# Token embedding, causal attention, product-key table lookup and second causal attention

A Trainium2 kernel in raw Bass, and a series of changes to it. Each change is traced through the code, then its result is given.

For each batch ScalarE, TensorE and VectorE walk the same `plan` over tiles of 128 tokens. `front(t)` runs the first attention over embedded rows, then scores the tile against product keys and prepares the second attention's queries. A choice picks TOPK table rows per head on VectorE, indirect gathers bring them into the four slots of `G`, and `combine_at` weighs each head's rows into `kv`, whose key and value halves feed the second attention in `back(t)`. The building of the next tile's rows and the later choices are interleaved with the heads of an attention. Counted semaphores order the engines, among them `s_max`, `s_exp` and `s_pt` inside an attention, `s_row`, `s_g` and `s_comb` along the gather path, and `s_ks` and `s_vs` for reuse of `kv`.

## The inputs

The reference program's inputs, by name, type and shape:

~~~text
x: int32 [2, 2048]
L0_tok_a_n: float32 [50257, 64]
L0_tok_b_n: float32 [50257, 64]
L0_tok_rule_transform: float32 [100, 64, 64]
L0_tok_token_rules: int32 [50257]
L0_tok_proj_w: float32 [64, 64]
L0_tok_proj_b: float32 [64]
L0_attn_key_matrices: float32 [8, 64, 64]
L0_attn_query_matrices: float32 [8, 64, 64]
L0_attn_value_in_matrices: float32 [8, 64, 64]
L0_attn_value_out_matrices: float32 [8, 64, 64]
L0_ffn_Wq_pk: float32 [64, 512]
L0_ffn_pk_keys: float32 [2, 64, 8, 32]
L0_ffn_Wq: float32 [64, 512]
L0_ffn_keys_table: float32 [32768, 64]
L0_ffn_values_table: float32 [32768, 64]
L0_ffn_Wo: float32 [512, 64]
~~~

## The kernel

This version passes the check below. Parts that the changes do not touch are left out, as marked.

~~~python
import math
from contextlib import ExitStack
import numpy as np
import concourse.bass as bass
from concourse import mybir
F32 = mybir.dt.float32
BF16 = mybir.dt.bfloat16
I32 = mybir.dt.int32
U32 = mybir.dt.uint32
ALU = mybir.AluOpType
ACT = mybir.ActivationFunctionType
AX = mybir.AxisListType.X
P = 128
BANK = 512
BLK = BANK // P
EPS = 1e-5
LOWEST = -3.0e38
TOPK = 16
RSQRT_SEED = 0x5F3759DF
ROUND = 1.5 * 2.0**23
def two_pi_parts():
    c1 = np.float32(6.28125)
    c2 = np.float32(np.floor((2 * math.pi - float(c1)) * 2.0**26) / 2.0**26)
    c3 = np.float32(2 * math.pi - float(c1) - float(c2))
    return float(c1), float(c2), float(c3)
def staircase():
    runs, at = [], 0
    for a in range(TOPK):
        n = TOPK // (a + 1)
        if runs and runs[-1][2] == n:
            runs[-1][1] += 1
        else:
            runs.append([a, 1, n, at])
        at += n
    return runs, at
def lm_block(nc, x, a_n, b_n, rule_transform, token_rules, proj_w, proj_b, key_m, query_m, vin_m,
             vout_m, wq_pk, pk_keys, wq, keys_table, values_table, wo, out):
    NB, S = x.shape
    T = S // P
    VOCAB, D = a_n.shape
    H = key_m.shape[0]
    PAIRS = H // 2
    NRULES = rule_transform.shape[0]
    RC = NRULES // 2
    MG = 5
    RG = RC // MG
    NKEYS = pk_keys.shape[1]
    ROWS = keys_table.shape[0]
    HROWS = ROWS // H
    NP = 2 * H
    RUNS, NC = staircase()
    SLOTS = 4
    EQH = 2
    LEAD = 3
    RING = LEAD + 1
    GT = 4
    CODE = 2 * ROWS
    assert CODE * NC < 2**24
    RS = RG // 5
    assert H == 8 and RG == 5 * RS and H // EQH == 4
    assert D == 64 and NKEYS == D and NRULES % (2 * MG) == 0
    kv_table = nc.dram_tensor("kv_table", [ROWS, 2 * D], F32, kind="Internal").ap()
    plan = [("embed", 0), ("rows", 0)]
    def plan_front(t):
        if t < T:
            if (t + 1) % GT == 0 and t + 1 < T:
                plan.append(("embed", (t + 1) // GT))
            plan.append(("front", t))
    for t in range(LEAD):
        plan_front(t)
        plan.append(("choice", t))
    for t in range(T):
        if t:
            plan.append(("back", t - 1))
        plan_front(t + LEAD)
    plan.append(("back", T - 1))
    chosen_in_back = lambda t: t + LEAD if t + LEAD < T else None
    heads_at = {}
    for t in range(T):
        if t == 0:
            places = [("front", LEAD - 1, h) for h in (1, 3, 5, 7)] + [("front", LEAD, h) for h in (1, 3, 5, 7)]
        elif t + LEAD < T:
            places = [("back", t - 1, h) for h in (2, 3, 5, 7)] + [("front", t + LEAD, h) for h in (0, 3, 6, 7)]
        elif t < T - 1:
            places = [("back", t - 1, h) for h in range(H)]
        else:
            places = [("back", t - 1, h) for h in (1, 3, 5, 7)] + [("back", t, h) for h in (3, 3, 5, 5)]
        for h in range(H):
            heads_at.setdefault(places[h], []).append((t, h))
    order = [(1 if what == "front" else 2, t) for what, t in plan if what in ("front", "back")]
    n_chunks = lambda t: (t + BLK) // BLK
    first_chunk, first_head, CHUNKS = {}, {}, 0
    for n, at in enumerate(order):
        first_chunk[at], first_head[at] = CHUNKS, n * H
        CHUNKS += H * n_chunks(at[1])
    with ExitStack() as ctx:
        def sb(name, shape, dt=F32):
            return ctx.enter_context(nc.sbuf_tensor(name, shape, dt))
        def sem(name):
            return ctx.enter_context(nc.semaphore(name))
# ... lines 101 to 114 left out
        A = sb("A", [P, NP * NKEYS])
# ... lines 116 to 121 left out
        half = sb("half", [P, 1])
        head_row = sb("head_row", [P, H, TOPK])
        place = sb("place", [P, NC])
        freq = sb("freq", [P, D])
# ... lines 126 to 153 left out
        G = sb("G", [P, SLOTS, TOPK, 2 * D])
# ... lines 155 to 163 left out
        bank = [ctx.enter_context(nc.psum_tensor(f"bank{i}", [P, BANK], F32)) for i in range(8)]
        SB, TB, VB, FB = bank[0:4], bank[4], bank[5:7], bank[7]
# ... lines 166 to 203 left out
                def load(dst, src):
                    sp.dma_start(dst, src).then_inc(s_wload, 16)
# ... lines 206 to 223 left out
                def step(ins):
                    steps[0] += 1
                    ins.then_inc(s_pool, 1)
                    pool.wait_ge(s_pool, steps[0])
# ... lines 228 to 293 left out
            def _(dve):
                for zero in (M1[D:P, :], A[D:P, :], Wq[D:P, :], projT[D:P, :], fT[D:P, :], q1[:], q2[:], WX1[:], WX2[:]):
                    last = nc.vector.memset(zero, 0.0)
                last.then_inc(s_cleared, 1)
                dve.wait_ge(s_cleared, 1)
                nc.vector.memset(WX1[D:D + 1, :, D:D + 1], 1.0)
                nc.vector.memset(WX2[D:D + 1, :, D:D + 1], 1.0)
                nc.vector.memset(pkD, 0.0).then_inc(s_zero, 1)
                nc.vector.memset(x1[:, :, D:D + 1], 1.0)
                nc.vector.memset(v2[:, :, :, D:D + 1], 1.0)
        def batch(b):
            with nc.Block() as block:
                @block.sync
                def _(sp):
                    x_tiles = x.rearrange("b (t p) -> b p t", p=P)
                    out_tiles = out.rearrange("b (t p) e -> b t p e", p=P)
                    with nc.allow_non_contiguous_dma(reason="one id for each partition"):
                        sp.dma_start(ids[:], x_tiles[bass.ds(b, 1), :, :].rearrange("o p t -> p (o t)")).then_inc(s_ids, 16)
                    for t in range(T):
                        sp.wait_ge(s_h, order.index((2, t)) + 1)
                        sp.dma_start(out_tiles[bass.ds(b, 1), t, :, :].rearrange("o p e -> p (o e)"),
                                     obuf[:, t % 2, :]).then_inc(s_out[t % 2], 16)
                    for n in range(2):
                        sp.wait_ge(s_out[n], 16 * T // 2)
                @block.gpsimd
                def _(pool):
                    def embedding(g):
                        if g >= 2:
                            pool.wait_ge(s_fT, GT * (g - 1))
                        for j in range(GT):
                            t = g * GT + j
                            at = bass.IndirectOffsetOnAxis(ap=ids[:, t:t + 1].bitcast(U32), axis=0)
                            e = g % 2
                            pool.indirect_dma_start(e_a[:, e, j, :], None, a_n, at).then_inc(s_emb[e], 16)
                            pool.indirect_dma_start(e_b[:, e, j, :], None, b_n, at).then_inc(s_emb[e], 16)
                            pool.indirect_dma_start(rule_i[:, e, j:j + 1], None, token_rules.unsqueeze(1), at).then_inc(s_emb[e], 16)
                    pool.wait_ge(s_ids, 16)
                    embedding(0)
# ... lines 332 to 350 left out
                    for slot in range(SLOTS):
                        pool.wait_ge(s_g[slot], 16 * TOPK * len(range(slot, T * H, SLOTS)))
                    nc.gpsimd.dma_reset(batch_sems)
                @block.scalar
                def _(act):
                    def attention(att, t):
                        g0, n0, n = first_chunk[att, t], first_head[att, t], n_chunks(t)
                        widths = [min(BLK, t + 1 - BLK * c) * P for c in range(n)]
                        total = H * n
                        def copy_probsT(k):
                            g, width = g0 + k, widths[k % n]
                            act.wait_ge(s_tr, g + 1)
                            if g >= 2:
                                act.wait_ge(s_pv, g - 1)
                            nc.scalar.copy(probsT[:, g % 2, 0:width], TB[:, 0:width]).then_inc(s_pt, 1)
                        def copy_zT(h):
                            act.wait_ge(s_pv, g0 + (h + 1) * n)
                            if n0 + h >= 2:
                                act.wait_ge(s_y, n0 + h - 1)
                            nc.scalar.copy(zT[:, h % 2, :], VB[h % 2][0:D + 1, 0:P]).then_inc(s_zTs, 1)
                        def new_keys(k):
                            if att == 2 and k < total and k % (2 * n) == 0:
                                copy_pair(t, k // (2 * n), g0 + k)
                        for k in range(min(4, total)):
                            new_keys(k)
                        for k in range(total + 2):
                            if n > 1 and 1 <= k <= total:
                                copy_probsT(k - 1)
                            if k < total:
                                h, c, g = k // n, k % n, g0 + k
                                if c == 0:
                                    beside(att, t, h)
                                    act.wait_ge(s_max, n0 + h + 1)
                                if g >= 4:
                                    act.wait_ge(s_tr, g - 3)
                                nc.scalar.activation(probs[:, g % 4, 0:widths[c]], SB[g % 4][:, 0:widths[c]], ACT.Exp,
                                                     bias=nmax[:, h:h + 1]).then_inc(s_exp, 1)
                            if n == 1 and 1 <= k <= total:
                                copy_probsT(k - 1)
                            new_keys(k + 4)
                            if k >= 2 and (k - 1) % n == 0:
                                copy_zT((k - 1) // n - 1)
                    def copy_pair(t, c, g):
                        act.wait_ge(s_comb, t * H + 2 * c + 2)
                        hs = slice(2 * c, 2 * c + 2)
                        nc.scalar.copy(k_rows[:, c * P:(c + 1) * P].rearrange("p (h f) -> p h f", f=D),
                                       kv[:, hs, 0:D]).then_inc(s_ks, 1)
                        nc.scalar.copy(v2[:, t, hs, 0:D], kv[:, hs, D:2 * D]).then_inc(s_vs, 1)
                        act.wait_ge(s_kT, t * PAIRS + c + 1)
                        nc.scalar.copy(k2T[:, c, t * P:(t + 1) * P], SB[g % 4][:, 0:P]).then_inc(s_kTs, 1)
                    def embed(g):
                        act.wait_ge(s_angle, g + 1)
                        nc.scalar.activation(trig[:, 2:4, :, :], trig[:, 2:4, :, :], ACT.Sin).then_inc(s_trig, 1)
                    def row_step(t, step):
                        done = t + 1
                        if step == 0:
                            act.wait_ge(s_fT, done)
                            nc.scalar.copy(fT[0:D, :], FB[0:D, 0:P]).then_inc(s_fTs, 1)
                        elif step == 1:
                            act.wait_ge(s_base, done)
                            if t:
                                act.wait_ge(s_mask, t * RG)
                            nc.scalar.activation(base2[:], FB[:, P:2 * P], ACT.Identity, bias=projb[:, 0:1])
                            nc.scalar.activation(rule_row[:], FB[:, 2 * P:3 * P], ACT.Identity,
                                                 bias=half[:, 0:1]).then_inc(s_bases, 1)
                        elif step == 7:
                            act.wait_ge(s_ruled, done * RG)
                            nc.scalar.copy(hT[:], FB[0:D, 0:P]).then_inc(s_hTs, 1)
                    def rows_end(t):
                        act.wait_ge(s_xT, t + 1)
                        nc.scalar.copy(x1T[:, t * P:(t + 1) * P], FB[:, 2 * P:3 * P]).then_inc(s_xTs, 1)
                    def choice_step(t, step):
                        if step == 4:
                            act.wait_ge(s_fd, t + 1)
                            w = weight[:, t % RING, :, :]
                            nc.scalar.activation(w, w, ACT.Exp).then_inc(s_fe, 1)
                    def beside(att, t, h):
                        if att == 1 and t + 1 < T:
                            row_step(t + 1, h)
                        if att == 2 and chosen_in_back(t) is not None:
                            choice_step(chosen_in_back(t), h)
                    def front(t):
                        done = t + 1
                        act.wait_ge(s_q1, done)
                        for r in range(2):
                            rows = slice(r * D, (r + 1) * D)
                            last = nc.scalar.copy(q1[rows, r:H:2, :], FB[rows, :].rearrange("p (c q) -> p c q", q=P))
                        last.then_inc(s_q1s, 1)
                        attention(1, t)
                        if t + 1 < T:
                            rows_end(t + 1)
                        act.wait_ge(s_x2T, done)
                        nc.scalar.copy(x2T[:], FB[:, 0:P]).then_inc(s_x2Ts, 1)
                        act.wait_ge(s_sim, done)
                        if t:
                            act.wait_ge(s_row, t)
                        for n in range(2):
                            last = nc.scalar.copy(work[:, n * BANK:(n + 1) * BANK], SB[n][:, :])
                        last.then_inc(s_sims, 1)
                        act.wait_ge(s_q2, done)
                        nc.scalar.mul(qT2[:, t % RING, :, :], FB[:, :].rearrange("p (c q) -> p c q", q=P),
                                      float(D) ** -0.5).then_inc(s_q2s, 1)
                    def back(t):
                        act.wait_ge(s_q2s, t + 1)
                        for r in range(2):
                            rows = slice(r * D, (r + 1) * D)
                            last = nc.scalar.copy(q2[rows, r:H:2, :], qT2[rows, t % RING, :, :])
                        last.then_inc(s_q2p, 1)
                        attention(2, t)
                    for what, t in plan:
                        if what == "embed":
                            embed(t)
                        elif what == "rows":
                            for step in range(H):
                                row_step(t, step)
                            rows_end(t)
                        elif what == "choice":
                            for step in range(H):
                                choice_step(t, step)
                        elif what == "front":
                            front(t)
                        elif what == "back":
                            back(t)
                @block.tensor
                def _(pe):
                    def attention(att, t):
                        g0, n0, n = first_chunk[att, t], first_head[att, t], n_chunks(t)
                        blocks = [min(BLK, t + 1 - BLK * c) for c in range(n)]
                        total = H * n
                        def scores(k):
# ... lines 481 to 490 left out
                            keys = slice(c * BANK, c * BANK + blocks[c] * P)
                            q = (q1 if att == 1 else q2)[:, h, :]
                            k_all = x1T[:, keys] if att == 1 else k2T[:, h // 2, keys]
                            diagonal = c == n - 1
                            last = nc.tensor.matmul(SB[g % 4][:, 0:blocks[c] * P], q, k_all, start=True, stop=not diagonal)
                            if diagonal:
                                last = nc.tensor.matmul(SB[g % 4][:, (blocks[c] - 1) * P:blocks[c] * P], ident_bf[:],
                                                        mask[:], start=False, stop=True)
                            last.then_inc(s_qk, 1)
                        def transposes(k):
                            g = g0 + k
                            pe.wait_ge(s_exp, g + 1)
                            if g >= 1:
                                pe.wait_ge(s_pt, g)
                            for j in range(blocks[k % n]):
                                last = nc.tensor.transpose(TB[:, j * P:(j + 1) * P],
                                                           probs[:, g % 4, j * P:(j + 1) * P], ident[:])
                            last.then_inc(s_tr, 1)
                        def weigh_values(k):
                            h, c, g = k // n, k % n, g0 + k
                            pe.wait_ge(s_pt, g + 1)
                            if c == 0 and n0 + h >= 2:
                                pe.wait_ge(s_acc, n0 + h - 1)
                            for j in range(blocks[c]):
                                at = c * BLK + j
                                v = x1[:, at, :] if att == 1 else v2[:, at, h, :]
                                last = nc.tensor.matmul(VB[h % 2][0:D + 1, 0:P], v, probsT[:, g % 2, j * P:(j + 1) * P],
                                                        start=at == 0, stop=at == t)
                            last.then_inc(s_pv, 1)
                        def project(h):
                            pe.wait_ge(s_zTs, n0 + h + 1)
                            nc.tensor.matmul(VB[h % 2][:, 0:D + 1], zT[:, h % 2, :], (WX1 if att == 1 else WX2)[:, h, :],
                                             start=True, stop=True).then_inc(s_y, 1)
                        for k in range(min(4, total)):
                            scores(k)
                        for k in range(total + 2):
                            values_first = n > 1 and k % n == 0
                            if values_first and k:
                                weigh_values(k - 1)
                            if k < total:
                                if k % n == 0 and att == 1 and t + 1 < T:
                                    row_step(t + 1, k // n)
                                transposes(k)
                            if k + 4 < total:
                                scores(k + 4)
                            if 1 <= k <= total and not values_first:
                                weigh_values(k - 1)
                            if k >= 2 and (k - 1) % n == 0:
                                project((k - 1) // n - 1)
                        pe.wait_ge(s_h, order.index((att, t)) + 1)
                    def row_step(t, step):
                        done = t + 1
                        if step == 0:
                            if t % GT == 0:
                                pe.wait_ge(s_four, t // GT + 1)
                            nc.tensor.transpose(FB[0:D, 0:P], e_a[:, t // GT % 2, t % GT, :], ident[:]).then_inc(s_fT, 1)
                        elif step == 1:
                            pe.wait_ge(s_fTs, done)
                            nc.tensor.matmul(FB[:, P:2 * P], projT[:], fT[:], start=True, stop=True)
                            nc.tensor.matmul(FB[:, 2 * P:3 * P], rule_of[:, t:t + 1].to_broadcast([P, P]), ident[:],
                                             start=True, stop=True).then_inc(s_base, 1)
                        elif step < 7:
                            for g in range((step - 2) * RS, (step - 1) * RS):
                                pe.wait_ge(s_mask, t * RG + g + 1)
                                for j in range(MG):
                                    c = g * MG + j
                                    last = nc.tensor.matmul(FB[0:D, 0:P], rules[:, c, :], masked[:, g % 2, j, :],
                                                            start=c == 0, stop=c == RC - 1)
                                last.then_inc(s_ruled, 1)
                        elif step == 7:
                            pe.wait_ge(s_hTs, done)
                            nc.tensor.transpose(FB[:, P:P + D], hT[:], ident[0:D, 0:D]).then_inc(s_h0, 1)
                    def rows_end(t):
                        pe.wait_ge(s_xd, t + 1)
                        nc.tensor.transpose(FB[:, 2 * P:3 * P], xd[:].rearrange("p r f -> p (r f)"), ident[:]).then_inc(s_xT, 1)
                        pe.wait_ge(s_xTs, t + 1)
                    def front(t):
                        done = t + 1
                        for c in range(PAIRS):
                            last = nc.tensor.matmul(FB[:, c * P:(c + 1) * P], M1[:, c * P:(c + 1) * P],
                                                    x1T[:, t * P:(t + 1) * P], start=True, stop=True)
                        last.then_inc(s_q1, 1)
                        pe.wait_ge(s_q1s, done)
                        attention(1, t)
                        if t + 1 < T:
                            rows_end(t + 1)
                        pe.wait_ge(s_x2, done)
                        nc.tensor.transpose(FB[:, 0:P], xd[:].rearrange("p r f -> p (r f)"), ident[:]).then_inc(s_x2T, 1)
                        pe.wait_ge(s_x2Ts, done)
                        for n in range(2):
                            last = nc.tensor.matmul(SB[n][:, :], x2T[:], A[:, n * BANK:(n + 1) * BANK], start=True, stop=True)
                        last.then_inc(s_sim, 1)
                        for c in range(PAIRS):
                            last = nc.tensor.matmul(FB[:, c * P:(c + 1) * P], Wq[:, c * P:(c + 1) * P], x2T[:],
                                                    start=True, stop=True)
                        last.then_inc(s_q2, 1)
                        pe.wait_ge(s_sims, done)
                        pe.wait_ge(s_q2s, done)
                    def back(t):
                        pe.wait_ge(s_q2p, t + 1)
                        attention(2, t)
                    for what, t in plan:
                        if what == "rows":
                            for step in range(H):
                                row_step(t, step)
                            rows_end(t)
                        elif what == "front":
                            front(t)
                        elif what == "back":
                            back(t)
                @block.vector
                def _(dve):
                    steps = [0]
                    def link(ins):
                        steps[0] += 1
                        ins.then_inc(s_dve, 1)
                        dve.wait_ge(s_dve, steps[0])
                    V = nc.vector
# ... lines 609 to 624 left out
                    def embed(g):
                        shape = [P, GT, D]
                        ang, k, sn, cs = (trig[:, n, :, :] for n in range(4))
                        link(V.tensor_tensor(ang, angular[:].unsqueeze(1).to_broadcast(shape),
                                             quotient[:, g * GT:(g + 1) * GT].unsqueeze(2).to_broadcast(shape), ALU.mult))
                        link(V.tensor_scalar(k, ang, 1.0 / (2.0 * math.pi), ROUND, ALU.mult, ALU.add))
                        link(V.tensor_scalar(k, k, ROUND, None, ALU.subtract))
                        for c in two_pi_parts():
                            link(V.scalar_tensor_tensor(ang, k, -c, ang, ALU.mult, ALU.add))
                        link(V.tensor_scalar(sn, ang, 3.1415925, -3.1415925, ALU.min, ALU.max))
                        link(V.scalar_tensor_tensor(cs, sn, -1.0, sn, ALU.mult, ALU.max))
                        V.tensor_scalar(cs, cs, -1.0, math.pi / 2, ALU.mult, ALU.add).then_inc(s_angle, 1)
                        dve.wait_ge(s_trig, g + 1)
                        dve.wait_ge(s_emb[g % 2], 16 * 3 * GT * (g // 2 + 1))
                        a, bb = e_a[:, g % 2, :, :], e_b[:, g % 2, :, :]
                        V.tensor_tensor(a, a, cs, ALU.mult)
                        link(V.tensor_tensor(bb, bb, sn, ALU.mult))
                        V.tensor_copy(rule_of[:, g * GT:(g + 1) * GT], rule_i[:, g % 2, :])
                        V.tensor_tensor(a, a, bb, ALU.add).then_inc(s_four, 1)
                    def layernorm_scale(src):
                        v, y, u = rs[:, 0:1], rs[:, 1:2], rs[:, 2:3]
                        link(V.bn_stats(stats[:], src))
                        link(V.bn_aggr(meanvar[:], stats[:]))
                        link(V.tensor_scalar(v, meanvar[:, 1:2], EPS, None, ALU.add))
                        link(V.tensor_scalar(u.bitcast(I32), v.bitcast(I32), 1, None, ALU.logical_shift_right))
                        link(V.tensor_scalar(y.bitcast(I32), u.bitcast(I32), -1.0, float(RSQRT_SEED), ALU.mult, ALU.add))
                        for _ in range(3):
                            link(V.tensor_scalar(u, y, y, v, ALU.mult, ALU.mult))
                            link(V.tensor_scalar(u, u, -0.5, 1.5, ALU.mult, ALU.add))
                            link(V.tensor_tensor(y, y, u, ALU.mult))
                    def combine_at(stage, tile, place):
                        for t, h in heads_at.get((stage, tile, place), ()):
                            n = t * H + h
                            slot = n % SLOTS
                            uses = len(range(slot, T * H, SLOTS))
                            if t:
                                dve.wait_ge(s_ks, (t - 1) * PAIRS + h // 2 + 1)
                                dve.wait_ge(s_vs, (t - 1) * PAIRS + h // 2 + 1)
                            dve.wait_ge(s_g[slot], 256 * (n // SLOTS + 1))
                            w = weight[:, t % RING, h, :]
                            acc = kv[:, h, :]
                            for r in range(TOPK):
                                if r == 0:
                                    last = V.tensor_scalar(acc, G[:, slot, 0, :], w[:, 0:1], None, ALU.mult)
                                else:
                                    link(last)
                                    last = V.scalar_tensor_tensor(acc, G[:, slot, r, :], w[:, r:r + 1], acc, ALU.mult, ALU.add)
                            last.then_inc(s_comb, 1)
                    def attention(att, t):
                        g0, n0, n = first_chunk[att, t], first_head[att, t], n_chunks(t)
                        widths = [min(BLK, t + 1 - BLK * c) * P for c in range(n)]
                        before, total = (h0[:], h1[:, t % RING, :]) if att == 1 else (h1[:, t % RING, :], obuf[:, t % 2, :])
                        def add(h):
                            dve.wait_ge(s_y, n0 + h + 1)
                            y = VB[h % 2]
                            link(V.reciprocal(rec[:, h % 2:h % 2 + 1], y[:, D:D + 1]))
                            last = V.scalar_tensor_tensor(total, y[:, 0:D], rec[:, h % 2:h % 2 + 1],
                                                          total if h else before, ALU.mult, ALU.add)
                            last.then_inc(s_acc, 1)
                            dve.wait_ge(s_acc, n0 + h + 1)
                        for h in range(H + 2):
                            if h < H:
                                for c in range(n):
                                    g = g0 + h * n + c
                                    dve.wait_ge(s_qk, g + 1)
                                    dst = nmax[:, h:h + 1] if n == 1 else mx[:, h % 2, c:c + 1]
                                    last = V.tensor_reduce(dst, SB[g % 4][:, 0:widths[c]], AX, ALU.max, negate=n == 1)
                                if n > 1:
                                    link(last)
                                    last = V.tensor_reduce(nmax[:, h:h + 1], mx[:, h % 2, 0:n], AX, ALU.max, negate=True)
                                last.then_inc(s_max, 1)
                            if att == 1 and t + 1 < T and h <= H:
                                row_step(t + 1, h)
                            if att == 2 and chosen_in_back(t) is not None and h < H:
                                choice_step(chosen_in_back(t), h)
                            combine_at("front" if att == 1 else "back", t, h)
                            if h >= 2:
                                add(h - 2)
                        nc.vector.sem_inc(s_h, 1)
                    def top8(values, largest, index, rank, n):
                        ranks = slice(rank, rank + 8)
                        for j in range(n):
                            last = V.max(largest[:, j, ranks], values[:, j, :])
                        link(last)
                        for j in range(n):
                            last = V.max_index(index[:, j, ranks], largest[:, j, ranks], values[:, j, :])
                        if rank + 8 < TOPK:
                            for j in range(n):
                                last = V.match_replace(values[:, j, :], largest[:, j, ranks], values[:, j, :], LOWEST)
                        link(last)
                    def row_step(t, step):
                        done = t + 1
                        if 1 <= step < 6:
                            dve.wait_ge(s_bases, done)
                            for g in range((step - 1) * RS, step * RS):
                                if t * RG + g >= 2:
                                    dve.wait_ge(s_ruled, t * RG + g - 1)
                                for j in range(MG):
                                    last = V.scalar_tensor_tensor(masked[:, g % 2, j, :], rule_row[:],
                                                                  2.0 * (g * MG + j), base2[:], ALU.is_equal, ALU.mult)
                                last.then_inc(s_mask, 1)
                        elif step == 8:
                            dve.wait_ge(s_h0, done)
                            link(V.tensor_copy(h0[:], FB[:, P:P + D]))
                            layernorm_scale(h0[:])
                            V.tensor_scalar(xd[:], h0[:].unsqueeze(1).to_broadcast([P, 2, D]), meanvar[:, 0:1],
                                            rs[:, 1:2], ALU.subtract, ALU.mult)
                            V.tensor_scalar(x1[:, t, 0:D], h0[:], meanvar[:, 0:1], rs[:, 1:2],
                                            ALU.subtract, ALU.mult).then_inc(s_xd, 1)
                    def front(t):
                        attention(1, t)
                        h = h1[:, t % RING, :]
                        layernorm_scale(h)
                        if t + 1 < T:
                            dve.wait_ge(s_xT, t + 2)
                        V.tensor_scalar(xd[:], h.unsqueeze(1).to_broadcast([P, 2, D]), meanvar[:, 0:1], rs[:, 1:2],
                                        ALU.subtract, ALU.mult).then_inc(s_x2, 1)
                    def choice_step(t, step):
                        done = t + 1
                        w = weight[:, t % RING, :, :]
                        if step == 0:
                            dve.wait_ge(s_sims, done)
                            top8(scores_pk, sv, si, 0, NP)
                        elif step == 1:
                            top8(scores_pk, sv, si, 8, NP)
                            s0, s1, i0, i1 = sv[:, 0:H, :], sv[:, H:NP, :], si[:, 0:H, :], si[:, H:NP, :]
                            link(V.scalar_tensor_tensor(jrow[:], i1, float(NKEYS), head_row[:], ALU.mult, ALU.add))
                            for a, rows, n, at in RUNS:
                                for dst, left, right in ((cand, s0, s1), (cand_row, i0, jrow)):
                                    if rows == 1:
                                        o, l, r = (dst[:, :, at:at + n], left[:, :, a:a + 1].to_broadcast([P, H, n]),
                                                   right[:, :, 0:n])
                                    else:
                                        shape = [P, H, rows, n]
                                        o = dst[:, :, at:at + rows * n].rearrange("p h (a b) -> p h a b", b=n)
                                        l = left[:, :, a:a + rows].unsqueeze(3).to_broadcast(shape)
                                        r = right[:, :, 0:n].unsqueeze(2).to_broadcast(shape)
                                    last = V.tensor_tensor(o, l, r, ALU.add)
                            link(last)
                            link(V.tensor_tensor(cand_row[:], cand_row[:], place[:].unsqueeze(1).to_broadcast([P, H, NC]),
                                                 ALU.add))
                        elif step == 2:
                            top8(cand, fv, fpos, 0, H)
                        elif step == 3:
                            top8(cand, fv, fpos, 8, H)
                            V.tensor_tensor(w, fv[:], fv[:, :, 0:1].to_broadcast([P, H, TOPK]), ALU.subtract).then_inc(s_fd, 1)
                            link(V.tensor_scalar(fcode[:], fpos[:], float(CODE), None, ALU.mult))
                        else:
                            hs = slice((step - 4) * EQH, (step - 3) * EQH)
                            far = work[:].rearrange("p (h r c) -> p h r c", h=EQH, c=NC)
                            shape = [P, EQH, TOPK, NC]
                            link(V.tensor_tensor(far, cand_row[:, hs, :].unsqueeze(2).to_broadcast(shape),
                                                 fcode[:, hs, :].unsqueeze(3).to_broadcast(shape), ALU.subtract))
                            link(V.tensor_reduce(fcode[:, hs, :], far, AX, ALU.min, apply_absolute_value=True))
                        if step == 7:
                            dve.wait_ge(s_fe, done)
                            link(V.tensor_reduce(wsum[:], w, AX, ALU.add))
                            link(V.reciprocal(wsum[:], wsum[:]))
                            link(V.tensor_tensor(w, w, wsum[:].unsqueeze(2).to_broadcast([P, H, TOPK]), ALU.mult))
                            V.tensor_copy(row_u[:, t % RING, :], fcode[:].rearrange("p h r -> p (h r)")).then_inc(s_row, 1)
                    def back(t):
                        if t >= 2:
                            dve.wait_ge(s_out[t % 2], 16 * (t // 2))
                        attention(2, t)
# ... lines 789 to 805 left out
_INS = ["x", "L0_tok_a_n", "L0_tok_b_n", "L0_tok_rule_transform", "L0_tok_token_rules", "L0_tok_proj_w",
# ... lines 807 to 809 left out
def kernel(**inputs):
# ... lines 811 to 816 left out
    for name in _INS:
        a = _np.ascontiguousarray(inputs[name])
        arrays[f"in_{name}"] = a
        args.append(nc.dram_tensor(f"in_{name}", a.shape, _mybir.dt.from_np(a.dtype), kind="ExternalInput").ap())
    b, s = inputs["x"].shape
    out = nc.dram_tensor("out_rows", (b, s, inputs["L0_tok_a_n"].shape[1]), _mybir.dt.float32, kind="ExternalOutput").ap()
# ... lines 823 to 826 left out
~~~

## The check

Each version is built for the chip and then run in the instruction-level simulator with its race detector on. The run must end, and the outputs must be finite and agree with the reference within bounds. A version can fail by a data race (a PSUM bank conflict among them), a semaphore race, a deadlock, NaN or inf, wrong values, a read of memory that it has not written, or a refusal by the build. The simulator fills memory that was never written with NaN and refuses most reads of bytes that still belong to an earlier tile.

## Change 1, to the kernel above

~~~diff
--- before.py
+++ after.py
@@ -661,14 +661,10 @@
                                 dve.wait_ge(s_ks, (t - 1) * PAIRS + h // 2 + 1)
                                 dve.wait_ge(s_vs, (t - 1) * PAIRS + h // 2 + 1)
                             dve.wait_ge(s_g[slot], 256 * (n // SLOTS + 1))
-                            w = weight[:, t % RING, h, :]
-                            acc = kv[:, h, :]
-                            for r in range(TOPK):
-                                if r == 0:
-                                    last = V.tensor_scalar(acc, G[:, slot, 0, :], w[:, 0:1], None, ALU.mult)
-                                else:
-                                    link(last)
-                                    last = V.scalar_tensor_tensor(acc, G[:, slot, r, :], w[:, r:r + 1], acc, ALU.mult, ALU.add)
+                            w = weight[:, t % RING, h, :].unsqueeze(2).to_broadcast([P, TOPK, 2 * D])
+                            rows = G[:, slot, :, :]
+                            link(V.tensor_tensor(rows, rows, w, ALU.mult))
+                            last = V.tensor_reduce(kv[:, h, :], rows.rearrange("p r f -> p f r"), AX, ALU.add)
                             last.then_inc(s_comb, 1)
                     def attention(att, t):
                         g0, n0, n = first_chunk[att, t], first_head[att, t], n_chunks(t)
~~~

The change replaces the chain of TOPK multiply-accumulates in `combine_at` with one in-place multiply of the `G` slot by broadcast weights and one `tensor_reduce` into `kv`. Two things are to be checked: whether the broadcast `w` and the rearranged `rows` pair each gathered row with its own weight and sum over `r` alone, and whether `G[:, slot]` is refilled only after both new instructions have finished.

`weight[:, t % RING, h, :]` holds TOPK = 16 values per partition. `unsqueeze(2)` makes it `[P, 16, 1]`, and the broadcast repeats each value over 2 * D = 128 columns, so element (r, f) of `w` is the weight of row r. `G[:, slot, :, :]` has the same (r, f) order. `rows.rearrange("p r f -> p f r")` puts r last, and the reduce over `AX` folds that dim, leaving 128 sums, the width of `kv[:, h, :]`. Each row meets its own weight and only r is summed.

The Trainium skill's page on VectorE says that a same-engine read after write needs a semaphore. `link` supplies it: the multiply raises `s_dve` and the queue waits for that count before the reduce. `s_comb` still rises once per head, on the reduce, which is the last reader of the slot and starts after the in-place write has finished. The gathers' own wait is among the lines left out, which the change does not touch; a wait on that count sees both instructions done. The wait for 256 = 16 gathers of 16 precedes the multiply, so every use starts from sixteen fresh rows, and the `s_ks` and `s_vs` waits still precede the write of `kv`.

Verdict: it passes the check.

Result: the version passed the check.

## Change 2, to the kernel above

~~~diff
--- before.py
+++ after.py
@@ -78,9 +78,13 @@
     heads_at = {}
     for t in range(T):
         if t == 0:
-            places = [("front", LEAD - 1, h) for h in (1, 3, 5, 7)] + [("front", LEAD, h) for h in (1, 3, 5, 7)]
+            places = ([("front", 1, h) for h in (5, 7)] + [("front", 2, h) for h in (1, 2, 4, 6)] +
+                      [("front", 3, h) for h in (1, 3)])
+        elif t == 1:
+            places = [("back", 0, h) for h in (0, 1, 3, 5)] + [("front", 4, h) for h in (1, 3, 5, 7)]
         elif t + LEAD < T:
-            places = [("back", t - 1, h) for h in (2, 3, 5, 7)] + [("front", t + LEAD, h) for h in (0, 3, 6, 7)]
+            places = ([("back", t - 1, h) for h in (1, 3, 5, 7)] +
+                      [("front", t + LEAD, h) for h in (1, 3, 5, 7)])
         elif t < T - 1:
             places = [("back", t - 1, h) for h in range(H)]
         else:
~~~

The change moves the points at which `combine_at` runs for the heads of tile 0, tile 1 and the middle tiles, with tile 0 starting in front 1. Two things are to be checked: whether the heads are still combined in the order that the `s_comb` and `s_g` counts assume, and whether each wait on `s_g`, `s_ks` and `s_vs` at a new place is met by work not queued behind it.

VectorE walks front 0 to 3, back 0, front 4, back 1, front 5 and so on. Tile 0's places are front 1 (5, 7), front 2 (1, 2, 4, 6) and front 3 (1, 3). Tile 1 takes back 0 and front 4, a middle tile back t - 1 and front t + 3. No list steps back, and each ends before the next tile's first place, so heads are combined in the order n = t * H + h. For a moved tile `copy_pair(t, c)` runs in back t, after front t + 3 has brought `s_comb` to (t + 1) * 8.

For `s_g`, choice 0 raises `s_row` ahead of front 1 on the same queue, choices 1 and 2 precede back 0, and choice t >= 3 ends in back t - 3. The slot's previous head, n - 4, is always combined earlier. For `s_ks` and `s_vs`, heads 0 to 3 need pairs 0 and 1 of tile t - 1. With one chunk ScalarE copies both before its first Exp. With n chunks pair 0 still goes out before the first Exp and pair 1 in iteration 2n - 4, needing `s_max` of head 0 or 1, posted before places 5 and 7. Heads 4 to 7 wait in the next front, when back t - 1 needs nothing more from VectorE.

Verdict: it passes the check.

Result: the version passed the check.

## Change 3, on top of change 2

~~~diff
--- before.py
+++ after.py
@@ -57,10 +57,12 @@
     CODE = 2 * ROWS
     assert CODE * NC < 2**24
     RS = RG // 5
+    assert LEAD == 3 and T > 2 * LEAD
     assert H == 8 and RG == 5 * RS and H // EQH == 4
     assert D == 64 and NKEYS == D and NRULES % (2 * MG) == 0
     kv_table = nc.dram_tensor("kv_table", [ROWS, 2 * D], F32, kind="Internal").ap()
     plan = [("embed", 0), ("rows", 0)]
+    rows_beside = lambda t: 0 < t and t + 1 < T
     def plan_front(t):
         if t < T:
             if (t + 1) % GT == 0 and t + 1 < T:
@@ -69,19 +71,26 @@
     for t in range(LEAD):
         plan_front(t)
         plan.append(("choice", t))
+        if t == 0:
+            plan.append(("rows", 1))
     for t in range(T):
         if t:
             plan.append(("back", t - 1))
         plan_front(t + LEAD)
     plan.append(("back", T - 1))
-    chosen_in_back = lambda t: t + LEAD if t + LEAD < T else None
+    def choice_beside(att, t, head):
+        if head % 2 == 0 and att == 2 and t + LEAD < T:
+            return t + LEAD, head // 2
+        if head % 2 == 0 and (att == 1 and t > LEAD or att == 2 and t == T - LEAD):
+            return (t - 1 if att == 1 else T - 1), H // 2 + head // 2
     heads_at = {}
     for t in range(T):
         if t == 0:
             places = ([("front", 1, h) for h in (5, 7)] + [("front", 2, h) for h in (1, 2, 4, 6)] +
                       [("front", 3, h) for h in (1, 3)])
         elif t == 1:
-            places = [("back", 0, h) for h in (0, 1, 3, 5)] + [("front", 4, h) for h in (1, 3, 5, 7)]
+            places = ([("front", 3, h) for h in (5, 7)] + [("back", 0, h) for h in (1, 5)] +
+                      [("front", 4, h) for h in (1, 3, 5, 7)])
         elif t + LEAD < T:
             places = ([("back", t - 1, h) for h in (1, 3, 5, 7)] +
                       [("front", t + LEAD, h) for h in (1, 3, 5, 7)])
@@ -429,10 +438,10 @@
                             w = weight[:, t % RING, :, :]
                             nc.scalar.activation(w, w, ACT.Exp).then_inc(s_fe, 1)
                     def beside(att, t, h):
-                        if att == 1 and t + 1 < T:
+                        if att == 1 and rows_beside(t):
                             row_step(t + 1, h)
-                        if att == 2 and chosen_in_back(t) is not None:
-                            choice_step(chosen_in_back(t), h)
+                        if att == 2 and h == 7 and t + LEAD < T:
+                            choice_step(t + LEAD, 4)
                     def front(t):
                         done = t + 1
                         act.wait_ge(s_q1, done)
@@ -441,7 +450,7 @@
                             last = nc.scalar.copy(q1[rows, r:H:2, :], FB[rows, :].rearrange("p (c q) -> p c q", q=P))
                         last.then_inc(s_q1s, 1)
                         attention(1, t)
-                        if t + 1 < T:
+                        if rows_beside(t):
                             rows_end(t + 1)
                         act.wait_ge(s_x2T, done)
                         nc.scalar.copy(x2T[:], FB[:, 0:P]).then_inc(s_x2Ts, 1)
@@ -532,7 +541,7 @@
                             if values_first and k:
                                 weigh_values(k - 1)
                             if k < total:
-                                if k % n == 0 and att == 1 and t + 1 < T:
+                                if k % n == 0 and att == 1 and rows_beside(t):
                                     row_step(t + 1, k // n)
                                 transposes(k)
                             if k + 4 < total:
@@ -576,7 +585,7 @@
                         last.then_inc(s_q1, 1)
                         pe.wait_ge(s_q1s, done)
                         attention(1, t)
-                        if t + 1 < T:
+                        if rows_beside(t):
                             rows_end(t + 1)
                         pe.wait_ge(s_x2, done)
                         nc.tensor.transpose(FB[:, 0:P], xd[:].rearrange("p r f -> p (r f)"), ident[:]).then_inc(s_x2T, 1)
@@ -697,10 +706,10 @@
                                     link(last)
                                     last = V.tensor_reduce(nmax[:, h:h + 1], mx[:, h % 2, 0:n], AX, ALU.max, negate=True)
                                 last.then_inc(s_max, 1)
-                            if att == 1 and t + 1 < T and h <= H:
+                            if att == 1 and rows_beside(t) and h <= H:
                                 row_step(t + 1, h)
-                            if att == 2 and chosen_in_back(t) is not None and h < H:
-                                choice_step(chosen_in_back(t), h)
+                            if h < H and choice_beside(att, t, h):
+                                choice_step(*choice_beside(att, t, h))
                             combine_at("front" if att == 1 else "back", t, h)
                             if h >= 2:
                                 add(h - 2)
@@ -739,7 +748,7 @@
                         attention(1, t)
                         h = h1[:, t % RING, :]
                         layernorm_scale(h)
-                        if t + 1 < T:
+                        if rows_beside(t):
                             dve.wait_ge(s_xT, t + 2)
                         V.tensor_scalar(xd[:], h.unsqueeze(1).to_broadcast([P, 2, D]), meanvar[:, 0:1], rs[:, 1:2],
                                         ALU.subtract, ALU.mult).then_inc(s_x2, 1)
~~~

The change schedules tile 1's rows after choice 0, splits later choices between a back and a following attention, and combines tile 1's first two heads in front 3. Two things are to be checked: whether `cand_row`, `fcode` and `work` stay valid from choice step 3 through step 7, and whether the `s_ks` and `s_vs` counts awaited by `combine_at` for tile 1 can be reached while front 3 is running.

`choice_beside` puts steps 0 to 3 of choice t + 3 at heads 0, 2, 4 and 6 of back t, and steps 4 to 7 in front t + 4, or in back T - 3 for tile T - 1. `cand_row` is written only in step 1, `fcode` only from step 3 on, and the next choice starts a back later. ScalarE refills `work` after a front's attention, behind `act.wait_ge(s_row, t)`, which the pending step 7 satisfies. The three buffers stay valid.

Front 3 has n0 = 3 * 8 = 24 and one chunk per head. `heads_at` puts (1, 0) at its place 5. There VectorE has raised `s_max` to 24 + 6 = 30 and then waits in `combine_at` for `s_ks` >= (1 - 1) * 4 + 0 + 1 = 1. Only `copy_pair` raises `s_ks`, and `new_keys` calls it only when `att == 2`; its first call is in back 0, which `plan` places after front 3. The count is 0.

ScalarE, still in front 3, needs `s_max` 31 for head 6. VectorE posts that at h = 6, behind its own wait. The copy stands behind ScalarE's wait and the maximum behind VectorE's, so neither moves. TensorE stops too, in `transposes(6)`, for `s_exp` 31: a deadlock.

Verdict: it deadlocks.

Result: the version deadlocked.

~~~text
DeadlockException: Deadlock detected!
simulate(): machine quiescent with 5 timeline(s) still parked — deadlock:
  Core 0: ACT waits for DVE, DVE waits for ACT.
  The program has branches, so an instruction said to be still to come may never run.
  Core 0: ACT is stuck at I-7129 (EventSemaphore, just before kernel.py:399): max_ready (Sem130) is 30 and must be >= 31. DVE I-22126 (TensorReduce, kernel.py:704) adds 1 on each pass of its loop, and DVE is stuck in that loop at I-23578; 255 more instructions would add to it.
  Core 0: DVE is stuck at I-23578 (EventSemaphore, just before kernel.py:681): k_rows_copied (Sem157) is 0 and must be >= 1. ACT I-7171 (TensorCopy, kernel.py:409) would add 1, but comes 27 instructions after I-7129, where ACT is stuck; 63 more instructions would add to it.
[cut]
~~~
